# A change to a kernel

A Trainium2 kernel in raw Bass. Each change is traced through the code before it is run; then its result is given, and at the end why.

## The inputs

The reference program's inputs, by name, type and shape:

~~~text
x: float32 [12500, 64]
src: int32 [212500]
dst: int32 [212500]
edge_type_4: int32 [212500]
edge_weight: float32 [212500]
L0_gnn_W: float32 [4, 64, 64]
L0_gnn_b: float32 [4, 64]
L0_gnn_w_ih: float32 [192, 64]
L0_gnn_w_hh: float32 [192, 64]
L0_gnn_b_ih: float32 [192]
L0_gnn_b_hh: float32 [192]
L1_gnn_W1a: float32 [64, 128]
L1_gnn_b1a: float32 [128]
L1_gnn_W1b: float32 [128, 128]
L1_gnn_b1b: float32 [128]
L1_gnn_W2a: float32 [128, 128]
L1_gnn_b2a: float32 [128]
L1_gnn_W2b: float32 [128, 64]
L1_gnn_b2b: float32 [64]
L2_gnn_W: float32 [64, 64]
L2_gnn_b: float32 [64]
L2_gnn_gamma: float32 [64]
L2_gnn_beta: float32 [64]
L3_gnn_W_self: float32 [64, 64]
L3_gnn_b_self: float32 [64]
L3_gnn_W_neigh: float32 [64, 64]
L3_gnn_b_neigh: float32 [64]
~~~

## The kernel

This version passes the check below. Parts that the changes do not touch are left out, as marked.

~~~python
import concourse.bass as bass
from concourse import mybir
from contextlib import ExitStack
N = 12500
H = 64
E = 212500
K = 4
HID = 128
P = 128
NT = -(-N // P)
NP = NT * P
LAST = N - (NT - 1) * P
RING = 64
GROUP = 8
BLOCK = 32
TP = -(-E // (P * RING)) * RING
B = 4
FULL = E // (P * B)
TR = TP // P
ROUNDS = TP // RING
OHS = 16
OHS_W = 8
CREDIT = 32
STORED = 16
AHEAD = OHS_W
PB = 2
NPB = NT // PB
FS = 4
EDGES_AT = 4
STEPS = 4
GIN1, GIN2, GCN, SAGE = 4, 5, 6, 7
PASSES = 8
EPS = 1e-5
CH = 14
NCH = NT // CH
NO_NODE = 20000
def build(nc, x, src, dst, edge_type, edge_weight, g_W, g_b, g_w_ih, g_w_hh, g_b_ih, g_b_hh,
          W1a, b1a, W1b, b1b, W2a, b2a, W2b, b2b, gcn_W, gcn_b, gamma, beta,
          W_self, b_self, W_neigh, b_neigh, out):
    fp32, bf16, i32, i16 = mybir.dt.float32, mybir.dt.bfloat16, mybir.dt.int32, mybir.dt.int16
    ALU, ACT, AX = mybir.AluOpType, mybir.ActivationFunctionType, mybir.AxisListType
    ds = bass.ds
    typed = [nc.dram_tensor(f"typed_table{i}", [NP * K, 3 * H], bf16) for i in range(2)]
    gin1_table = nc.dram_tensor("gin1_table", [NP, 3 * H], bf16)
    gin2_table = nc.dram_tensor("gin2_table", [NP, 3 * HID], bf16)
    gcn_table = nc.dram_tensor("gcn_table", [NP, 3 * H], bf16)
    sage_table = nc.dram_tensor("sage_table", [NP, 3 * H], bf16)
    tables = [typed[0], typed[1], typed[0], typed[1], gin1_table, gin2_table, gcn_table, sage_table]
    def width(p):
        return HID if p == GIN2 else H
    ctx = ExitStack()
    with ctx:
        def sb(name, shape, dt):
            return ctx.enter_context(nc.sbuf_tensor(name, shape, dt))
        def bank(name):
            return ctx.enter_context(nc.psum_tensor(name, [P, 512], fp32))
        def sem(name):
            return ctx.enter_context(nc.semaphore(name))
        x_all = sb("x_all", [P, NT, H], fp32)
        h_all = sb("h_all", [P, NT, H], fp32)
        big = sb("big", [P, NT * P], fp32)
        ring = sb("ring", [P, RING * 3 * H], bf16)
        onehot = sb("onehot", [P, max(OHS, 3 * OHS_W) * B * P], bf16)
        onehot_edge = sb("onehot_edge", [P, 3 * B * P], bf16)
        typed_idx = sb("typed_idx", [P, TP], i32)
        src_idx = sb("src_idx", [P, TP], i32)
        dst_id = sb("dst_id", [P, TP], i16)
        w_f = sb("w_f", [P, TP], fp32)
        idx_stage = sb("idx_stage", [P, 2, BLOCK], i32)
        zeros = sb("zeros", [P, 3 * HID], bf16)
        zero_row = sb("zero_row", [P, H], fp32)
        ones_bf = sb("ones_bf", [P, 1], bf16)
# ... lines 73 to 80 left out
        mask_last = sb("mask_last", [P, 1], fp32)
        first_ids = sb("first_ids", [P, P, B], i16)
        node_ids = sb("node_ids", [P, P, B], i16)
        matches = sb("matches", [P, P, B], bf16)
        open_col = sb("open_col", [P, 1], fp32)
        first_open = sb("first_open", [1, NT + 2], i32)
        ahead_end = sb("ahead_end", [1, NT + 1], i32)
        count = sb("count", [P, NT], fp32)
        inv_count = sb("inv_count", [P, NT], fp32)
        deg_rsqrt = sb("deg_rsqrt", [P, NT], fp32)
        agg_sum = sb("agg_sum", [P, HID], fp32)
        aggT = sb("aggT", [H + 1, P], fp32)
        aggT_wide = sb("aggT_wide", [P, P], fp32)
# ... lines 94 to 151 left out
        at_x = at_rest + 2 * PB * K * H
        first_x = ring_f[:, at_x:at_x + 2 * (PB + 1) * H].rearrange("p (b n) -> p b n", b=2)
        at_T = at_x + 2 * (PB + 1) * H
        firstT = ring_f[0:H + 1, at_T:at_T + 2 * PB * P].rearrange("p (b n) -> p b n", b=2)
        ps_agg, ps_count, ps_T, ps_gates = bank("ps_agg"), bank("ps_count"), bank("ps_T"), bank("ps_gates")
        ps_typed, ps_u, ps_v, ps_T2 = bank("ps_typed"), bank("ps_u"), bank("ps_v"), bank("ps_T2")
        loaded = sem("loaded")
        edges_loaded = sem("edges_loaded")
        x_loaded = sem("x_loaded")
        state_loaded = sem("state_loaded")
        pads_set = sem("pads_set")
        consts_made = sem("consts_made")
        dve_consts = sem("dve_consts")
# ... lines 165 to 180 left out
        edge_ready = sem("edge_ready")
# ... lines 182 to 191 left out
        agg_ready = sem("agg_ready")
# ... lines 193 to 245 left out
        EDGE_ROWS = E // TP
        EDGE_REST = E - EDGE_ROWS * TP
        LOADS = 25
        ALL_LOADED = 16 * LOADS
        @block.sync
        def _(sp):
            def load_x(to, done):
                sp.dma_start(to[:, 0:NT - 1, :],
                             x[0:(NT - 1) * P, :].rearrange("(d p) f -> p d f", p=P)).then_inc(done, 16)
                sp.dma_start(to[0:LAST, NT - 1, :], x[(NT - 1) * P:N, :]).then_inc(done, 16)
# ... lines 256 to 268 left out
                    def store_first(b, q):
                        sp.wait_ge(first_lo, b + 1)
                        sp.dma_start(typed[0].ap().rearrange("(n k) f -> n (k f)", k=K)[ds(b * PB * P, PB * P), :]
                                     .rearrange("(t p) f -> p t f", p=P),
                                     first_stage[:, q, :].rearrange("p (t f) -> p t f", t=PB)
                                     ).then_inc(first_written[q], 16)
                    def store_some(a, b):
                        with sp.Fori(a, b) as i:
                            for q in range(FS):
                                store_first(i * FS + q, q)
# ... lines 279 to 283 left out
                def stage_block(b, half):
                    sp.dma_start(idx_stage[:, half, :], idx[:, ds(b * BLOCK, BLOCK)]
                                 ).then_inc(idx_staged[half], 16)
                def relay(i, g):
                    sp.wait_ge(group_landed[g], (i + 1 + ROUNDS * p) * 16 * GROUP)
                    sp.sem_inc(gathered, GROUP // B)
# ... lines 290 to 308 left out
        def _(pool):
# ... lines 310 to 339 left out
            def copy_first(b, q):
                nc.gpsimd.tensor_copy(first_x[:, q, 0:PB * H],
                                      x_all[:, ds(b * PB, PB), :].rearrange("p t f -> p (t f)")
                                      ).then_inc(first_copied, 1)
            def keep_first(b, q):
                pool.wait_ge(firstT_copied, b + 1)
                pool.sem_inc(pool_go, 1)
                nc.gpsimd.tensor_copy(featT[:, ds(b * PB * P, PB * P)], firstT[0:H, q, :]).then_inc(first_kept, 1)
# ... lines 348 to 360 left out
            for p in range(PASSES):
# ... lines 362 to 387 left out
                if p == GCN:
                    def rest_of(c):
                        return squares.rearrange("p (d f) -> p d f", f=H)[:, c * CH:(c + 1) * CH, :]
                    pool.wait_ge(bn_scale, 1)
                    for c in range(NCH):
                        hc = h_all[:, c * CH:(c + 1) * CH, :]
                        nc.gpsimd.tensor_tensor(hc, hc, gamma_all[:, :].rearrange("p (o f) -> p o f", o=1)
                                                .to_broadcast([P, CH, H]), ALU.mult).then_inc(ch_scaled, 1)
                    for c in range(NCH + 1):
                        if c < NCH:
# ... lines 398 to 406 left out
        def _(pe):
# ... lines 408 to 419 left out
            def typed_rows(p, d):
                pe.wait_ge(row_ready, NT * p + 1 + d)
                nc.tensor.transpose(ps_T2[:, 0:P], row_new[:, :], ident[:, :]).then_inc(rowT_ready, 1)
                pe.wait_ge(rowT_copied, NT * p + 1 + d)
                nc.tensor.matmul(ps_typed[:, 0:K * H], hT_new[:, :], typed_w[:, :],
                                 start=True, stop=True).then_inc(typed_ready, 1)
            first_T, first_M = (ps_T, ps_T2), (ps_typed, ps_gates)
            def turn_first(b, q, warm):
                pe.wait_ge(first_copied, b + 1)
                if warm:
                    pe.wait_ge(firstT_copied, b - 1)
                for t in range(PB):
                    last = nc.tensor.transpose(first_T[q][:, t * P:(t + 1) * P],
                                               first_x[:, q, t * H:t * H + P], ident[:, :])
                last.then_inc(firstT_ready, 1)
            def type_first(b, q, warm):
                pe.wait_ge(firstT_copied, b + 1)
                if warm:
                    pe.wait_ge(first_left, b - 1)
                for t in range(PB):
                    last = nc.tensor.matmul(first_M[q][:, t * K * H:(t + 1) * K * H], firstT[:, q, t * P:(t + 1) * P],
                                            typed_w[:, :], start=True, stop=True)
                last.then_inc(first_typed, 1)
            def lay_out_edges():
                pe.wait_ge(edges_linear, 1)
                turn = [ps_u, ps_v]
                for j in range(TR):
                    if j >= 2:
                        pe.wait_ge(edges_copied, j - 1)
                    for a, t in enumerate((src_lin, typed_lin, dst_lin, w_lin)):
                        last = nc.tensor.transpose(turn[j % 2][:, a * P:(a + 1) * P], t[:, j * P:(j + 1) * P],
                                                   ident[:, :])
                    last.then_inc(edges_turned, 1)
            turn_first(0, 0, False)
            turn_first(1, 1, False)
# ... lines 455 to 475 left out
            pe.wait_ge(open_ready, 1)
            for p in range(PASSES):
                F3 = 3 * width(p)
                slots = RING * H // width(p)
                parts = 3 if p == SAGE else 1
                oh_slots = OHS_W if p == SAGE else OHS
                def batch_product(onehots, g, last):
                    row0 = pe.snap((g % (slots // B)) * (B * F3))
                    for k in range(parts * B):
                        end = last and k == parts * B - 1
                        oh = onehots(k // B).rearrange("p (n b) -> p b n", b=B)[:, k % B, :]
                        if p == 0:
                            nc.tensor.matmul(ps_count[:, 0:1], oh, ones_bf[:, :], start=False, stop=end)
                        ins = nc.tensor.matmul(ps_agg[:, 0:F3], oh, ring[:, ds(row0 + (k % B) * F3, F3)],
                                               start=False, stop=end)
                    return ins
                def node_tile(d):
                    lo = pe.value_load(first_open[0:1, ds(d, 1)], min_val=0, max_val=FULL)
                    hi = pe.value_load(first_open[0:1, ds(d + 1, 1)], min_val=0, max_val=FULL)
                    nc.tensor.matmul(ps_agg[:, 0:F3], zeros[:, 0:P], zeros[:, 0:F3], start=True, stop=False)
                    if p == 0:
                        nc.tensor.matmul(ps_count[:, 0:1], zeros[:, 0:P], zeros[:, 0:1], start=True, stop=False)
                    with pe.If(lo < hi):
                        with pe.Fori(lo, hi) as g:
                            pe.wait_ge(onehot_ready, g + (1 + FULL * p))
                            pe.wait_ge(gathered, g + (1 + TP // B * p))
                            slot = pe.snap((g % oh_slots) * (parts * B * P))
                            batch_product(lambda a: onehot[:, ds(slot + a * (B * P), B * P)], g, False
                                          ).then_inc(batch_used, 1)
                    pe.wait_ge(edge_ready, d + (1 + (NT + 1) * p))
                    pe.wait_ge(gathered, hi + (1 + TP // B * p))
                    batch_product(lambda a: onehot_edge[:, a * B * P:(a + 1) * B * P], hi, True).then_inc(agg_ready, 1)
                    here = NT * p + 1
                    if p == SAGE:
                        pe.wait_ge(x_cur_ready, d + 1)
                        nc.tensor.transpose(ps_T2[:, 0:P], row_new[:, :], ident[:, :]).then_inc(xT_ready, 1)
                    pe.wait_ge(sum_ready, here + d)
                    nc.tensor.transpose(ps_T[:, 0:P], agg_sum[:, :], ident[:, :]).then_inc(aggT_ready, 1)
                    if p < STEPS:
                        pe.wait_ge(hT_cur_ready, here + d)
# ... lines 516 to 518 left out
                        nc.tensor.matmul(ps_gates[:, 0:4 * H], aggT[:, :], gate_in_w[:, :],
                                         start=False, stop=True).then_inc(gates_ready, 1)
                        if p < STEPS - 1:
                            typed_rows(p, d)
                    elif p in (GIN1, GIN2):
# ... lines 524 to 532 left out
                        O = HID if p == GIN1 else H
                        nc.tensor.matmul(ps_v[:, 0:O], uT[:, :], (w1b if p == GIN1 else w2b)[:, :],
                                         start=True, stop=False)
                        nc.tensor.matmul(ps_v[:, 0:O], ones_row[:, :], b1b_row if p == GIN1 else b2b_row,
                                         start=False, stop=True).then_inc(v_ready, 1)
                    elif p == GCN:
                        pe.wait_ge(aggT_copied, here + d)
                        nc.tensor.matmul(ps_u[:, 0:H], aggT[0:H, :], gcn_w[:, :],
                                         start=True, stop=True).then_inc(o_ready, 1)
                        pe.wait_ge(relu_done, d + 1)
                        last_tile = isinstance(d, int)
                        if not last_tile:
                            nc.tensor.matmul(ps_count[:, 0:H], ones_mean[:, :],
                                             h_all[:, ds(d, 1), :].rearrange("p o f -> p (o f)"),
                                             start=False, stop=False)
                        else:
                            nc.tensor.matmul(ps_count[:, 0:H], mean_last[:, :], h_all[:, d, :],
                                             start=False, stop=True).then_inc(bn_mean, 1)
                    else:
                        pe.wait_ge(xT_copied, d + 1)
                        nc.tensor.matmul(ps_v[:, 0:H], hT_new[0:H, :], self_wT[:, :], start=True, stop=False)
                        nc.tensor.matmul(ps_v[:, 0:H], ones_row[:, :], b_self_row, start=False, stop=False)
                        nc.tensor.matmul(ps_v[:, 0:H], ones_row[:, :], b_neigh_row, start=False, stop=False)
                        pe.wait_ge(aggT_copied, here + d)
                        nc.tensor.matmul(ps_v[:, 0:H], aggT[0:H, :], neigh_wT[:, :],
                                         start=False, stop=True).then_inc(o_ready, 1)
                if p == GCN:
                    nc.tensor.matmul(ps_count[:, 0:H], ones_mean[:, :], zero_row[:, :], start=True, stop=False)
                if p < GCN:
                    with pe.Fori(0, NT) as d:
                        node_tile(d)
                else:
                    with pe.Fori(0, NT - 1) as d:
                        node_tile(d)
                    node_tile(NT - 1)
                if p == GCN:
                    cols, part = CH * H, CH * H // 2
                    for c in range(NCH):
                        pe.wait_ge(bn_squared, c + 1)
                        for k in range(2):
                            last = nc.tensor.matmul(ps_u[:, 0:part], ones_mean[:, :],
                                                    squares[:, c * cols + k * part:c * cols + (k + 1) * part],
                                                    start=c + k == 0, stop=c == NCH - 1 and k == 1)
                    last.then_inc(bn_var, 1)
        @block.scalar
        def _(act):
# ... lines 579 to 604 left out
            def split_and_store(p, d, source, groups, W, table_rows):
                at = NT * p + d
                hi, mid = stage_parts(groups, W)[0:2]
                act.wait_ge(table_written, at * 16 + STORED)
                act.activation(hi, source, ACT.Copy).then_inc(hi_ready, 1)
                act.wait_ge(rest_ready, at + 1)
                act.activation(mid, rest[:, 0:groups * W].rearrange("p (k w) -> p k w", k=groups), ACT.Copy
                               ).then_inc(mid_ready, 1)
                act.wait_ge(lo_ready, at + 1)
                act.dma_start(table_rows, stage_flat[:, 0:3 * W * groups]).then_inc(table_written, 16)
            stage_flat = stage[:, :, :].rearrange("p k n -> p (k n)")
            def stage_parts(groups, W):
                v = stage_flat[:, 0:3 * W * groups].rearrange("p (k a w) -> p k a w", k=groups, a=3)
                return [v[:, :, a, :] for a in range(3)]
            def typed_rows(p, d):
                at = NT * p + 1
                act.wait_ge(rowT_ready, at + d)
                act.activation(hT_new[0:H, :], ps_T2[0:H, 0:P], ACT.Copy).then_inc(rowT_copied, 1)
                act.activation(featT[:, ds(d * P, P)], ps_T2[0:H, 0:P], ACT.Copy)
                act.wait_ge(typed_ready, at + d)
                to = typed[(p + 1) % 2].ap().rearrange("(n k) f -> n (k f)", k=K)[ds(d * P, P), :]
                split_and_store(p, d, ps_typed[:, 0:K * H].rearrange("p (k w) -> p k w", k=K), K, H, to)
            first_T, first_M = (ps_T, ps_T2), (ps_typed, ps_gates)
            def first_part(t, a):
                return t.rearrange("p (k a w) -> p k a w", k=PB * K, a=3)[:, :, a, :]
            def copy_firstT(b, q, warm):
                act.wait_ge(firstT_ready, b + 1)
                if warm:
                    act.wait_ge(first_kept, b - 1)
                act.activation(firstT[0:H, q, :], first_T[q][0:H, 0:PB * P], ACT.Copy).then_inc(firstT_copied, 1)
            def hi_first(b, q, s, round_):
                act.wait_ge(first_typed, b + 1)
                if round_ is not None:
                    act.wait_ge(first_written[s], round_ * 16)
                act.activation(first_part(first_stage[:, s, :], 0),
                               first_M[q][:, :].rearrange("p (k w) -> p k w", w=H), ACT.Copy).then_inc(first_hi, 1)
            def mid_first(b, q, s):
                act.wait_ge(first_left, b + 1)
                act.activation(first_part(first_stage[:, s, :], 1),
                               first_rest[:, q, :].rearrange("p (k w) -> p k w", w=H), ACT.Copy
                               ).then_inc(first_mid, 1)
# ... lines 646 to 662 left out
            def layernorm_root(k, d):
                act.wait_ge(var_ready, NT * k + 1 + d)
                act.activation(std[:, 0:1], moments[:, 1:2], ACT.Sqrt, bias=eps_col[:, :]).then_inc(std_ready, 1)
            for p in range(PASSES):
                here = NT * p + 1
                if p == 1:
                    act.wait_ge(deg_ready, 1)
                    act.activation(deg_rsqrt[:, :], std[:, :], ACT.Sqrt).then_inc(deg_root, 1)
                def node_tile(d):
                    if p < STEPS:
                        act.activation(hT_cur[0:H, :], featT[:, ds(d * P, P)], ACT.Copy
                                       ).then_inc(hT_cur_ready, 1)
                    if p == SAGE:
                        act.activation(row_new[:, 0:H], x_all[:, ds(d, 1), :].rearrange("p o f -> p (o f)"), ACT.Copy
                                       ).then_inc(x_cur_ready, 1)
                        act.wait_ge(xT_ready, d + 1)
                        act.activation(hT_new[0:H, :], ps_T2[0:H, 0:P], ACT.Copy).then_inc(xT_copied, 1)
                    act.wait_ge(aggT_ready, here + d)
                    if p == GIN2:
                        act.activation(aggT_wide[:, :], ps_T[:, 0:P], ACT.Copy).then_inc(aggT_copied, 1)
                    else:
                        act.activation(aggT[0:H, :], ps_T[0:H, 0:P], ACT.Copy).then_inc(aggT_copied, 1)
                    if p < STEPS:
                        act.wait_ge(gates_ready, here + d)
                        act.activation(gates[:, :], ps_gates[:, 0:2 * H], ACT.Tanh, scale=0.5
                                       ).then_inc(sig_ready, 1)
                        act.wait_ge(cand_ready, here + d)
                        act.activation(cand_act[:, :], cand[:, :], ACT.Tanh).then_inc(tanh_ready, 1)
                        if p < STEPS - 1:
                            typed_rows(p, d)
                        else:
                            layernorm_root(0, d)
                            act.wait_ge(source_ready, d + 1)
                            split_and_store(p, d, row_new[:, 0:H].rearrange("p (k w) -> p k w", k=1), 1, H,
                                            gin1_table.ap()[ds(d * P, P), :])
                    elif p in (GIN1, GIN2):
                        base = NT * (p - GIN1) + 1
                        act.wait_ge(u_ready, base + d)
                        act.activation(uT[:, :], ps_u[:, 0:P], ACT.Relu,
                                       bias=(b1a_col if p == GIN1 else b2a_col)[:, :]).then_inc(u_copied, 1)
                        act.wait_ge(v_ready, base + d)
                        if p == GIN1:
                            act.activation(row_new[:, :], ps_v[:, 0:HID], ACT.Relu).then_inc(v_copied, 1)
                            act.drain()
                            split_and_store(p, d, row_new[:, :].rearrange("p (k w) -> p k w", k=1), 1, HID,
                                            gin2_table.ap()[ds(d * P, P), :])
                        else:
                            act.activation(v_row[:, :], ps_v[:, 0:H], ACT.Relu).then_inc(v_copied, 1)
                            layernorm_root(1, d)
                            act.wait_ge(source_ready, NT + 1 + d)
                            split_and_store(p, d, row_new[:, 0:H].rearrange("p (k w) -> p k w", k=1), 1, H,
                                            gcn_table.ap()[ds(d * P, P), :])
                    elif p == GCN:
                        act.wait_ge(o_biased, d + 1)
                        act.activation(h_all[:, ds(d, 1), :].rearrange("p o f -> p (o f)"), o_row[:, :], ACT.Relu
                                       ).then_inc(relu_done, 1)
                    else:
                        layernorm_root(2, d)
                        act.wait_ge(out_ready, d + 1)
                        if isinstance(d, int):
                            act.dma_start(out[d * P:N, :], out_row[0:LAST, :]).then_inc(out_written, 16)
                        else:
                            act.dma_start(out[ds(d * P, P), :], out_row[:, :]).then_inc(out_written, 16)
                        act.wait_ge(out_written, d * 16 + 16)
# ... lines 727 to 736 left out
                    def chunk(c):
                        sq = squares.rearrange("p (d f) -> p d f", f=H)[:, c * CH:(c + 1) * CH, :]
                        return (h_all[:, c * CH:(c + 1) * CH, :], sq, x_all[:, c * CH:(c + 1) * CH, :],
                                ring_stage[:, c % 4])
# ... lines 741 to 746 left out
                    def square(c):
                        hc, sq, xc, st = chunk(c)
                        act.wait_ge(ch_centred, c + 1)
                        act.activation(sq, hc, ACT.Square).then_inc(ch_squared, 1)
                    def root(c):
                        act.wait_ge(ch_var, c + 1)
                        act.activation(std[:, c * CH:(c + 1) * CH], ln_rstd[:, c * CH:(c + 1) * CH], ACT.Sqrt,
                                       bias=eps_col[:, :], scale=1.0 / H).then_inc(ch_std, 1)
                    def high(c):
                        hc, sq, xc, st = chunk(c)
                        act.wait_ge(ch_done, c + 1)
                        if c >= 4:
                            act.wait_ge(sage_written[c % 4], 16)
                        act.activation(st[:, :, 0:H], xc, ACT.Copy).then_inc(ch_hi, 1)
                    def middle(c):
                        hc, sq, xc, st = chunk(c)
                        act.wait_ge(ch_rest, c + 1)
                        act.activation(st[:, :, H:2 * H], sq, ACT.Copy).then_inc(ch_mid, 1)
# ... lines 765 to 773 left out
        def _(dve):
# ... lines 775 to 788 left out
            v.tensor_copy(self_wT[:, :], ps_gates[0:H, 2 * P:2 * P + H])
            v.tensor_copy(neigh_wT[:, :], ps_gates[0:H, 3 * P:3 * P + H]).then_inc(w_copied, 1)
            def first_part(t, a):
                return t.rearrange("p (k a w) -> p k a w", k=PB * K, a=3)[:, :, a, :]
            def rest_first(b, q, s):
                dve.wait_ge(first_hi, b + 1)
                v.tensor_tensor(first_rest[:, q, :].rearrange("p (k w) -> p k w", w=H),
                                (ps_typed, ps_gates)[q][:, :].rearrange("p (k w) -> p k w", w=H),
                                first_part(first_stage[:, s, :], 0), ALU.subtract).then_inc(first_left, 1)
            def lo_first(b, q, s):
                dve.wait_ge(first_mid, b + 1)
                v.tensor_tensor(first_part(first_stage[:, s, :], 2),
                                first_rest[:, q, :].rearrange("p (k w) -> p k w", w=H),
                                first_part(first_stage[:, s, :], 1), ALU.subtract).then_inc(first_lo, 1)
            def lay_out_edges():
# ... lines 804 to 809 left out
                for j in range(TR):
                    dve.wait_ge(edges_turned, j + 1)
                    for a, to in enumerate((src_idx, typed_idx, dst_id, dst_f, w_f)):
                        last = v.tensor_copy(to[:, :].rearrange("e (p j) -> e j p", j=TR)[:, j, :],
                                             turn[j % 2][:, (0, 1, 2, 2, 3)[a] * P:((0, 1, 2, 2, 3)[a] + 1) * P])
                    last.then_inc(edges_copied, 1)
            for lo, hi in ((0, EDGES_AT), (EDGES_AT, NPB // FS)):
                with dve.Fori(lo, hi) as i:
# ... lines 818 to 826 left out
            dve.drain()
            v.reduce_sum(open_col[0:NT, :], below, axis=AX.X).then_inc(open_counted, 1)
            dve.wait_ge(open_turned, 1)
            v.tensor_copy(first_open[0:1, 1:NT + 1], ps_count[0:1, 0:NT])
            v.tensor_copy(first_open[0:1, NT + 1:NT + 2], ps_count[0:1, NT - 1:NT])
            dve.drain()
            v.tensor_scalar(ahead_end[:, :], first_open[:, 0:NT + 1], float(AHEAD), None, ALU.add)
            dve.drain()
            v.tensor_tensor(ahead_end[:, :], ahead_end[:, :], first_open[:, 1:NT + 2], ALU.min)
            dve.drain().then_inc(open_ready, 1)
            dve.wait_ge(open_ready, 1)
            stage_flat = stage[:, :, :].rearrange("p k n -> p (k n)")
            def split(p, d, source, groups, W):
                at = NT * p + 1
                parts = stage_flat[:, 0:3 * W * groups].rearrange("p (k a w) -> p k a w", k=groups, a=3)
                r = rest[:, 0:groups * W].rearrange("p (k w) -> p k w", k=groups)
                dve.wait_ge(hi_ready, at + d)
                v.tensor_tensor(r, source, parts[:, :, 0, :], ALU.subtract).then_inc(rest_ready, 1)
                dve.wait_ge(mid_ready, at + d)
                v.tensor_tensor(parts[:, :, 2, :], r, parts[:, :, 1, :], ALU.subtract).then_inc(lo_ready, 1)
            def typed_rows(p, d):
                split(p, d, ps_typed[:, 0:K * H].rearrange("p (k w) -> p k w", k=K), K, H)
            def tile(t, d):
                return t[:, ds(d, 1), :].rearrange("p o f -> p (o f)")
            def layernorm(k, d, to):
                dve.drain()
                v.bn_stats(stats6[:, :], y_row[:, :])
                dve.drain()
                v.bn_aggr(moments[:, :], stats6[:, :]).then_inc(var_ready, 1)
                dve.wait_ge(std_ready, NT * k + 1 + d)
                v.reciprocal(rstd[:, :], std[:, 0:1])
                dve.drain()
                return v.tensor_scalar(to, y_row[:, :], moments[:, 0:1], rstd[:, :], ALU.subtract, ALU.mult)
            dve.wait_ge(x_loaded, 32)
            dve.wait_ge(state_loaded, 16)
            for p in range(PASSES):
                W = width(p)
                if p == 1:
                    v.tensor_scalar(inv_count[:, :], count[:, :], 1.0, None, ALU.max)
                    v.tensor_scalar(std[:, :], count[:, :], 1.0, 1.0, ALU.add, ALU.max).then_inc(deg_ready, 1)
                    dve.drain()
                    v.reciprocal(inv_count[:, :], inv_count[:, :])
# ... lines 869 to 880 left out
                oh_slots = OHS_W if p == SAGE else OHS
                def make_onehots(to, g):
                    there = dst_id[:, ds(g * B, B)].rearrange("p (o b) -> p o b", o=1).to_broadcast([P, P, B])
                    if p < SAGE:
                        return v.tensor_tensor(to.rearrange("p (n b) -> p n b", b=B), node_ids[:, :, :], there,
                                               ALU.is_equal)
                    dve.drain()
                    v.tensor_tensor(matches[:, :, :], node_ids[:, :, :], there, ALU.is_equal)
                    dve.drain()
                    for a in range(3):
                        w = w_parts[:, a, :][:, ds(g * B, B)].rearrange("p (o b) -> p o b", o=1)
                        last = v.tensor_tensor(to[:, a * B * P:(a + 1) * B * P].rearrange("p (n b) -> p n b", b=B),
                                               matches[:, :, :], w.to_broadcast([P, P, B]), ALU.mult)
                    return last
                def full_onehots(lo, hi):
                    with dve.If(lo < hi):
                        with dve.Fori(lo, hi) as g:
                            if p == SAGE:
                                dve.wait_ge(batch_used, g + (FULL * p + CREDIT - oh_slots + 1))
                                dve.sem_inc(dve_go, 1)
                            else:
                                dve.wait_ge(batch_used, g + (FULL * p + CREDIT - oh_slots + 1))
                            slot = dve.snap((g % oh_slots) * (parts * B * P))
                            make_onehots(onehot[:, ds(slot, parts * B * P)], g).then_inc(onehot_ready, 1)
                def open_of(row, d):
                    return dve.value_load(row[0:1, ds(d, 1)], min_val=0, max_val=FULL)
                def onehots_ahead(d):
                    v.tensor_scalar(node_ids[:, :, :], node_ids[:, :, :], float(P), None, ALU.add)
                    dve.drain()
                    full_onehots(open_of(first_open, d), open_of(ahead_end, d))
                    make_onehots(onehot_edge[:, 0:parts * B * P], open_of(first_open, d + 1)
                                 ).then_inc(edge_ready, 1)
                v.tensor_copy(node_ids[:, :, :], first_ids[:, :, :])
                dve.drain()
                onehots_ahead(0)
                def node_tile(d):
                    full_onehots(open_of(ahead_end, d), open_of(first_open, d + 1))
                    here = NT * p + 1
                    dve.wait_ge(agg_ready, here + d)
                    if p == 0:
                        v.tensor_copy(count[:, ds(d, 1)], ps_count[:, 0:1])
                    if p == SAGE:
                        by_count = inv_count[:, ds(d, 1)]
                        v.tensor_scalar(agg_sum[:, 0:W], ps_agg[:, 2 * W:3 * W], by_count, None, ALU.mult)
                        for part in (1, 0):
                            dve.drain()
                            last = v.scalar_tensor_tensor(out=agg_sum[:, 0:W], in0=ps_agg[:, part * W:(part + 1) * W],
                                                          scalar=by_count, in1=agg_sum[:, 0:W],
                                                          op0=ALU.mult, op1=ALU.add)
                    else:
                        v.tensor_copy(agg_sum[:, 0:W], ps_agg[:, 2 * W:3 * W])
                        for part in (1, 0):
                            dve.drain()
                            last = v.tensor_tensor(agg_sum[:, 0:W], ps_agg[:, part * W:(part + 1) * W],
                                                   agg_sum[:, 0:W], ALU.add)
                    if p in (GIN1, GIN2):
                        dve.drain()
                        last = v.tensor_tensor(agg_sum[:, 0:W], agg_sum[:, 0:W],
                                               tile(x_all if p == GIN1 else gin_h, d), ALU.add)
                    if p == GCN:
                        dve.drain()
                        last = v.scalar_tensor_tensor(out=agg_sum[:, 0:H], in0=tile(x_all, d),
                                                      scalar=deg_rsqrt[:, ds(d, 1)], in1=agg_sum[:, 0:H],
                                                      op0=ALU.mult, op1=ALU.add)
                    last.then_inc(sum_ready, 1)
                    if p == GCN:
                        dve.drain()
                        v.tensor_tensor(tile(x_all, d), tile(x_all, d), beta_all[:, :], ALU.add)
                    if p in (GIN1, GIN2, SAGE):
                        onehots_ahead(d + 1)
                    if p < STEPS:
                        dve.wait_ge(sig_ready, here + d)
                        v.scalar_tensor_tensor(out=cand[:, :], in0=gates[:, 0:H], scalar=1.0,
                                               in1=ps_gates[:, 3 * H:4 * H], op0=ALU.add, op1=ALU.mult)
                        dve.drain()
                        v.scalar_tensor_tensor(out=cand[:, :], in0=cand[:, :], scalar=0.5,
# ... lines 957 to 964 left out
                        def new_state(to):
                            return v.scalar_tensor_tensor(out=to, in0=diff[:, :], scalar=0.5, in1=cand_act[:, :],
                                                          op0=ALU.mult, op1=ALU.add)
                        if p < STEPS - 1:
                            new_state(row_new[:, 0:H]).then_inc(row_ready, 1)
                            dve.drain()
                            v.tensor_copy(tile(h_all, d), row_new[:, 0:H])
                            onehots_ahead(d + 1)
                            typed_rows(p, d)
                        else:
                            new_state(y_row[:, :])
                            dve.drain()
                            v.tensor_tensor(y_row[:, :], y_row[:, :], tile(x_all, d), ALU.add)
                            onehots_ahead(d + 1)
                            layernorm(0, d, row_new[:, 0:H]).then_inc(source_ready, 1)
                            dve.drain()
                            v.tensor_copy(tile(x_all, d), row_new[:, 0:H])
                            split(p, d, row_new[:, 0:H].rearrange("p (k w) -> p k w", k=1), 1, H)
                    elif p == GIN1:
                        dve.wait_ge(v_copied, d + 1)
# ... lines 985 to 995 left out
                        split(p, d, row_new[:, 0:H].rearrange("p (k w) -> p k w", k=1), 1, H)
                    elif p == GCN:
                        dve.wait_ge(o_ready, d + 1)
                        v.scalar_tensor_tensor(out=o_row[:, :], in0=ps_u[:, 0:H], scalar=deg_rsqrt[:, ds(d, 1)],
                                               in1=gcn_b_all[:, :], op0=ALU.mult, op1=ALU.add
                                               ).then_inc(o_biased, 1)
                        onehots_ahead(d + 1)
                        dve.wait_ge(relu_done, d + 1)
                    else:
                        dve.wait_ge(o_ready, NT + 1 + d)
                        v.tensor_tensor(y_row[:, :], ps_v[:, 0:H], tile(x_all, d), ALU.add)
                        layernorm(2, d, out_row[:, :]).then_inc(out_ready, 1)
                if p < GCN:
                    with dve.Fori(0, NT) as d:
                        node_tile(d)
                else:
                    with dve.Fori(0, NT - 1) as d:
                        node_tile(d)
                    node_tile(NT - 1)
                if p == GCN:
                    def over(t, n):
                        return t[:, :].rearrange("p (o f) -> p o f", o=1).to_broadcast([P, n, H])
                    def chunk(c):
                        sq = squares.rearrange("p (d f) -> p d f", f=H)[:, c * CH:(c + 1) * CH, :]
                        return (h_all[:, c * CH:(c + 1) * CH, :], sq, x_all[:, c * CH:(c + 1) * CH, :],
                                ring_stage[:, c % 4])
                    def per_node(t, c):
                        return t[:, c * CH:(c + 1) * CH].rearrange("p (d o) -> p d o", o=1).to_broadcast([P, CH, H])
# ... lines 1024 to 1026 left out
                    for c in range(NCH):
                        hc, sq, xc, st = chunk(c)
                        last = v.tensor_tensor(hc, hc, over(mean_all, CH), ALU.subtract)
                        if c == NCH - 1:
                            dve.drain()
                            last = v.tensor_scalar(h_all[:, NT - 1, :], h_all[:, NT - 1, :], mask_last[:, :], None,
                                                   ALU.mult)
                        last.then_inc(bn_centred, 1)
                    dve.wait_ge(bn_var, 1)
                    v.tensor_reduce(out=var_all[:, :], in_=ps_u[:, 0:CH * H // 2].rearrange("p (g c) -> p c g", c=H),
                                    axis=AX.X, op=ALU.add).then_inc(bn_var_copied, 1)
                    dve.wait_ge(bn_std, 1)
                    v.reciprocal(var_all[:, :], var_all[:, :])
# ... lines 1040 to 1042 left out
                    def centre(c):
                        hc, sq, xc, st = chunk(c)
                        dve.drain()
                        dve.wait_ge(ch_scaled, c + 1)
                        v.tensor_tensor(hc, hc, xc, ALU.add)
                        dve.drain()
                        v.reduce_sum(ln_sum[:, c * CH:(c + 1) * CH], hc, axis=AX.X)
                        dve.drain()
                        v.tensor_scalar(ln_sum[:, c * CH:(c + 1) * CH], ln_sum[:, c * CH:(c + 1) * CH], 1.0 / H, None,
                                        ALU.mult)
                        dve.drain()
                        v.tensor_tensor(hc, hc, per_node(ln_sum, c), ALU.subtract).then_inc(ch_centred, 1)
                    def scale(c):
                        hc, sq, xc, st = chunk(c)
                        dve.wait_ge(ch_squared, c + 1)
                        v.reduce_sum(ln_rstd[:, c * CH:(c + 1) * CH], sq, axis=AX.X).then_inc(ch_var, 1)
                        dve.wait_ge(ch_std, c + 1)
                        v.reciprocal(ln_rstd[:, c * CH:(c + 1) * CH], std[:, c * CH:(c + 1) * CH])
                        dve.drain()
                        v.tensor_tensor(xc, hc, per_node(ln_rstd, c), ALU.mult).then_inc(ch_done, 1)
                    for c in range(NCH + 1):
                        if c < NCH:
# ... lines 1065 to 1067 left out
_INS = ['x', 'src', 'dst', 'edge_type_4', 'edge_weight', 'L0_gnn_W', 'L0_gnn_b', 'L0_gnn_w_ih', 'L0_gnn_w_hh',
# ... lines 1069 to 1071 left out
def kernel(**inputs):
# ... lines 1073 to 1078 left out
    for name in _INS:
        a = _np.ascontiguousarray(inputs[name])
        arrays[f"in_{name}"] = a
        args.append(nc.dram_tensor(f"in_{name}", a.shape, _mybir.dt.from_np(a.dtype), kind="ExternalInput").ap())
    out = nc.dram_tensor("out_0", (N, H), _mybir.dt.float32, kind="ExternalOutput").ap()
# ... lines 1084 to 1087 left out
~~~

## The check

Each version is built for the chip and then run in the instruction-level simulator with its race detector on. The run must end, and the outputs must be finite and agree with the reference within bounds. A version can fail by a data race, a semaphore race, a deadlock, NaN or inf, wrong values, a read of memory that it has not written, or a refusal by the build. The simulator fills memory that was never written with NaN and refuses most reads of bytes that still belong to an earlier tile.

## Change 1, to the kernel above

~~~diff
--- before.py
+++ after.py
@@ -22,7 +22,6 @@
 OHS_W = 8
 CREDIT = 32
 STORED = 16
-AHEAD = OHS_W
 PB = 2
 NPB = NT // PB
 FS = 4
@@ -61,7 +60,7 @@
         big = sb("big", [P, NT * P], fp32)
         ring = sb("ring", [P, RING * 3 * H], bf16)
         onehot = sb("onehot", [P, max(OHS, 3 * OHS_W) * B * P], bf16)
-        onehot_edge = sb("onehot_edge", [P, 3 * B * P], bf16)
+        onehot_edge = [sb(f"onehot_edge{i}", [P, 3 * B * P], bf16) for i in range(2)]
         typed_idx = sb("typed_idx", [P, TP], i32)
         src_idx = sb("src_idx", [P, TP], i32)
         dst_id = sb("dst_id", [P, TP], i16)
@@ -84,7 +83,6 @@
         matches = sb("matches", [P, P, B], bf16)
         open_col = sb("open_col", [P, 1], fp32)
         first_open = sb("first_open", [1, NT + 2], i32)
-        ahead_end = sb("ahead_end", [1, NT + 1], i32)
         count = sb("count", [P, NT], fp32)
         inv_count = sb("inv_count", [P, NT], fp32)
         deg_rsqrt = sb("deg_rsqrt", [P, NT], fp32)
@@ -155,6 +153,8 @@
         firstT = ring_f[0:H + 1, at_T:at_T + 2 * PB * P].rearrange("p (b n) -> p b n", b=2)
         ps_agg, ps_count, ps_T, ps_gates = bank("ps_agg"), bank("ps_count"), bank("ps_T"), bank("ps_gates")
         ps_typed, ps_u, ps_v, ps_T2 = bank("ps_typed"), bank("ps_u"), bank("ps_v"), bank("ps_T2")
+        def agg_bank(p, q):
+            return ps_agg if q == 0 else ps_u if p < STEPS else ps_gates
         loaded = sem("loaded")
         edges_loaded = sem("edges_loaded")
         x_loaded = sem("x_loaded")
@@ -479,32 +479,34 @@
                 slots = RING * H // width(p)
                 parts = 3 if p == SAGE else 1
                 oh_slots = OHS_W if p == SAGE else OHS
-                def batch_product(onehots, g, last):
+                def batch_product(onehots, g, last, q):
                     row0 = pe.snap((g % (slots // B)) * (B * F3))
                     for k in range(parts * B):
                         end = last and k == parts * B - 1
                         oh = onehots(k // B).rearrange("p (n b) -> p b n", b=B)[:, k % B, :]
                         if p == 0:
-                            nc.tensor.matmul(ps_count[:, 0:1], oh, ones_bf[:, :], start=False, stop=end)
-                        ins = nc.tensor.matmul(ps_agg[:, 0:F3], oh, ring[:, ds(row0 + (k % B) * F3, F3)],
+                            nc.tensor.matmul(ps_count[:, q:q + 1], oh, ones_bf[:, :], start=False, stop=end)
+                        ins = nc.tensor.matmul(agg_bank(p, q)[:, 0:F3], oh, ring[:, ds(row0 + (k % B) * F3, F3)],
                                                start=False, stop=end)
                     return ins
-                def node_tile(d):
+                def add_up(d, q):
                     lo = pe.value_load(first_open[0:1, ds(d, 1)], min_val=0, max_val=FULL)
                     hi = pe.value_load(first_open[0:1, ds(d + 1, 1)], min_val=0, max_val=FULL)
-                    nc.tensor.matmul(ps_agg[:, 0:F3], zeros[:, 0:P], zeros[:, 0:F3], start=True, stop=False)
+                    nc.tensor.matmul(agg_bank(p, q)[:, 0:F3], zeros[:, 0:P], zeros[:, 0:F3], start=True, stop=False)
                     if p == 0:
-                        nc.tensor.matmul(ps_count[:, 0:1], zeros[:, 0:P], zeros[:, 0:1], start=True, stop=False)
+                        nc.tensor.matmul(ps_count[:, q:q + 1], zeros[:, 0:P], zeros[:, 0:1], start=True, stop=False)
                     with pe.If(lo < hi):
                         with pe.Fori(lo, hi) as g:
                             pe.wait_ge(onehot_ready, g + (1 + FULL * p))
                             pe.wait_ge(gathered, g + (1 + TP // B * p))
                             slot = pe.snap((g % oh_slots) * (parts * B * P))
-                            batch_product(lambda a: onehot[:, ds(slot + a * (B * P), B * P)], g, False
+                            batch_product(lambda a: onehot[:, ds(slot + a * (B * P), B * P)], g, False, q
                                           ).then_inc(batch_used, 1)
-                    pe.wait_ge(edge_ready, d + (1 + (NT + 1) * p))
+                    pe.wait_ge(edge_ready, d + (1 + NT * p))
                     pe.wait_ge(gathered, hi + (1 + TP // B * p))
-                    batch_product(lambda a: onehot_edge[:, a * B * P:(a + 1) * B * P], hi, True).then_inc(agg_ready, 1)
+                    batch_product(lambda a: onehot_edge[q][:, a * B * P:(a + 1) * B * P], hi, True, q
+                                  ).then_inc(agg_ready, 1)
+                def finish(d):
                     here = NT * p + 1
                     if p == SAGE:
                         pe.wait_ge(x_cur_ready, d + 1)
@@ -540,7 +542,7 @@
                         nc.tensor.matmul(ps_u[:, 0:H], aggT[0:H, :], gcn_w[:, :],
                                          start=True, stop=True).then_inc(o_ready, 1)
                         pe.wait_ge(relu_done, d + 1)
-                        last_tile = isinstance(d, int)
+                        last_tile = isinstance(d, int) and d == NT - 1
                         if not last_tile:
                             nc.tensor.matmul(ps_count[:, 0:H], ones_mean[:, :],
                                              h_all[:, ds(d, 1), :].rearrange("p o f -> p (o f)"),
@@ -558,13 +560,15 @@
                                          start=False, stop=True).then_inc(o_ready, 1)
                 if p == GCN:
                     nc.tensor.matmul(ps_count[:, 0:H], ones_mean[:, :], zero_row[:, :], start=True, stop=False)
-                if p < GCN:
-                    with pe.Fori(0, NT) as d:
-                        node_tile(d)
-                else:
-                    with pe.Fori(0, NT - 1) as d:
-                        node_tile(d)
-                    node_tile(NT - 1)
+                add_up(0, 0)
+                with pe.Fori(0, NT // 2 - 1) as i:
+                    add_up(i * 2 + 1, 1)
+                    finish(i * 2)
+                    add_up(i * 2 + 2, 0)
+                    finish(i * 2 + 1)
+                add_up(NT - 1, 1)
+                finish(NT - 2)
+                finish(NT - 1)
                 if p == GCN:
                     cols, part = CH * H, CH * H // 2
                     for c in range(NCH):
@@ -830,9 +834,6 @@
             v.tensor_copy(first_open[0:1, 1:NT + 1], ps_count[0:1, 0:NT])
             v.tensor_copy(first_open[0:1, NT + 1:NT + 2], ps_count[0:1, NT - 1:NT])
             dve.drain()
-            v.tensor_scalar(ahead_end[:, :], first_open[:, 0:NT + 1], float(AHEAD), None, ALU.add)
-            dve.drain()
-            v.tensor_tensor(ahead_end[:, :], ahead_end[:, :], first_open[:, 1:NT + 2], ALU.min)
             dve.drain().then_inc(open_ready, 1)
             dve.wait_ge(open_ready, 1)
             stage_flat = stage[:, :, :].rearrange("p k n -> p (k n)")
@@ -904,34 +905,33 @@
                             make_onehots(onehot[:, ds(slot, parts * B * P)], g).then_inc(onehot_ready, 1)
                 def open_of(row, d):
                     return dve.value_load(row[0:1, ds(d, 1)], min_val=0, max_val=FULL)
-                def onehots_ahead(d):
+                def tile_onehots(d, q):
                     v.tensor_scalar(node_ids[:, :, :], node_ids[:, :, :], float(P), None, ALU.add)
                     dve.drain()
-                    full_onehots(open_of(first_open, d), open_of(ahead_end, d))
-                    make_onehots(onehot_edge[:, 0:parts * B * P], open_of(first_open, d + 1)
+                    full_onehots(open_of(first_open, d), open_of(first_open, d + 1))
+                    make_onehots(onehot_edge[q][:, 0:parts * B * P], open_of(first_open, d + 1)
                                  ).then_inc(edge_ready, 1)
                 v.tensor_copy(node_ids[:, :, :], first_ids[:, :, :])
                 dve.drain()
-                onehots_ahead(0)
-                def node_tile(d):
-                    full_onehots(open_of(ahead_end, d), open_of(first_open, d + 1))
+                def finish(d, q):
+                    ps_sum = agg_bank(p, q)
                     here = NT * p + 1
                     dve.wait_ge(agg_ready, here + d)
                     if p == 0:
-                        v.tensor_copy(count[:, ds(d, 1)], ps_count[:, 0:1])
+                        v.tensor_copy(count[:, ds(d, 1)], ps_count[:, q:q + 1])
                     if p == SAGE:
                         by_count = inv_count[:, ds(d, 1)]
-                        v.tensor_scalar(agg_sum[:, 0:W], ps_agg[:, 2 * W:3 * W], by_count, None, ALU.mult)
+                        v.tensor_scalar(agg_sum[:, 0:W], ps_sum[:, 2 * W:3 * W], by_count, None, ALU.mult)
                         for part in (1, 0):
                             dve.drain()
-                            last = v.scalar_tensor_tensor(out=agg_sum[:, 0:W], in0=ps_agg[:, part * W:(part + 1) * W],
+                            last = v.scalar_tensor_tensor(out=agg_sum[:, 0:W], in0=ps_sum[:, part * W:(part + 1) * W],
                                                           scalar=by_count, in1=agg_sum[:, 0:W],
                                                           op0=ALU.mult, op1=ALU.add)
                     else:
-                        v.tensor_copy(agg_sum[:, 0:W], ps_agg[:, 2 * W:3 * W])
+                        v.tensor_copy(agg_sum[:, 0:W], ps_sum[:, 2 * W:3 * W])
                         for part in (1, 0):
                             dve.drain()
-                            last = v.tensor_tensor(agg_sum[:, 0:W], ps_agg[:, part * W:(part + 1) * W],
+                            last = v.tensor_tensor(agg_sum[:, 0:W], ps_sum[:, part * W:(part + 1) * W],
                                                    agg_sum[:, 0:W], ALU.add)
                     if p in (GIN1, GIN2):
                         dve.drain()
@@ -946,8 +946,6 @@
                     if p == GCN:
                         dve.drain()
                         v.tensor_tensor(tile(x_all, d), tile(x_all, d), beta_all[:, :], ALU.add)
-                    if p in (GIN1, GIN2, SAGE):
-                        onehots_ahead(d + 1)
                     if p < STEPS:
                         dve.wait_ge(sig_ready, here + d)
                         v.scalar_tensor_tensor(out=cand[:, :], in0=gates[:, 0:H], scalar=1.0,
@@ -969,13 +967,11 @@
                             new_state(row_new[:, 0:H]).then_inc(row_ready, 1)
                             dve.drain()
                             v.tensor_copy(tile(h_all, d), row_new[:, 0:H])
-                            onehots_ahead(d + 1)
                             typed_rows(p, d)
                         else:
                             new_state(y_row[:, :])
                             dve.drain()
                             v.tensor_tensor(y_row[:, :], y_row[:, :], tile(x_all, d), ALU.add)
-                            onehots_ahead(d + 1)
                             layernorm(0, d, row_new[:, 0:H]).then_inc(source_ready, 1)
                             dve.drain()
                             v.tensor_copy(tile(x_all, d), row_new[:, 0:H])
@@ -999,19 +995,20 @@
                         v.scalar_tensor_tensor(out=o_row[:, :], in0=ps_u[:, 0:H], scalar=deg_rsqrt[:, ds(d, 1)],
                                                in1=gcn_b_all[:, :], op0=ALU.mult, op1=ALU.add
                                                ).then_inc(o_biased, 1)
-                        onehots_ahead(d + 1)
                         dve.wait_ge(relu_done, d + 1)
                     else:
                         dve.wait_ge(o_ready, NT + 1 + d)
                         v.tensor_tensor(y_row[:, :], ps_v[:, 0:H], tile(x_all, d), ALU.add)
                         layernorm(2, d, out_row[:, :]).then_inc(out_ready, 1)
-                if p < GCN:
-                    with dve.Fori(0, NT) as d:
-                        node_tile(d)
-                else:
-                    with dve.Fori(0, NT - 1) as d:
-                        node_tile(d)
-                    node_tile(NT - 1)
+                tile_onehots(0, 0)
+                with dve.Fori(0, NT // 2 - 1) as i:
+                    tile_onehots(i * 2 + 1, 1)
+                    finish(i * 2, 0)
+                    tile_onehots(i * 2 + 2, 0)
+                    finish(i * 2 + 1, 1)
+                tile_onehots(NT - 1, 1)
+                finish(NT - 2, 0)
+                finish(NT - 1, 1)
                 if p == GCN:
                     def over(t, n):
                         return t[:, :].rearrange("p (o f) -> p o f", o=1).to_broadcast([P, n, H])
~~~

### Trace

**Step 1. The hunks in order.**
- `AHEAD` goes, and `onehot_edge` becomes two SBUF tensors.
- `ahead_end` goes.
- `agg_bank(p, q)` is new: `ps_agg` for q = 0; for q = 1, `ps_u` when p < 4, else `ps_gates`.
- `batch_product` takes q, and its count goes to `ps_count[:, q:q + 1]`.
- PE `node_tile` splits into `add_up(d, q)` and `finish(d)`; the `edge_ready` target becomes `d + (1 + NT * p)`.
- `last_tile` also requires `d == NT - 1`.
- The PE loop becomes a two-tile pipeline.
- DVE drops the two ops that made `ahead_end`.
- `onehots_ahead` becomes `tile_onehots(d, q)`; DVE `finish(d, q)` reads `agg_bank(p, q)` and count column q.
- Four inner `onehots_ahead(d + 1)` calls go, and the DVE loop takes the PE loop's shape.

**Step 2. Do the loops cover every tile?**
NT = ceil(12500/128) = 98, so `Fori(0, NT // 2 - 1)` runs i = 0..47. Before it comes tile 0. Trip 0 adds 1, finishes 0, adds 2, finishes 1. Trip 24 adds 49, finishes 48, adds 50, finishes 49. Trip 47 adds 95, finishes 94, adds 96, finishes 95. The tail adds 97 and finishes 96 and 97. Each tile is added and finished once, even tiles with q = 0 and odd tiles with q = 1. DVE has the same sequence.

**Step 3. Does the `edge_ready` count agree?**
`tile_onehots` runs for d = 0..97, which is 98 increments per pass. Pass 0 tile 0 waits for 1, tile 97 for 98, and pass 1 tile 0 for 99. The former NT + 1 counted a call for tile 98 that is gone. The printed waits agree. FULL = 212500 // 512 = 415 batches per pass, and `onehot_ready` still gains 415: tile d makes first_open[d] to first_open[d+1] in one range where two adjoining ranges stood.

**Step 4. Can DVE overwrite an edge one-hot in use?**
`tile_onehots(2, 0)` writes `onehot_edge[0]`, last read by `add_up(0, 0)`. DVE ran `finish(0, 0)` before it, with `dve.wait_ge(agg_ready, here + d)`, target 1. The edge product increments that on its last matmul, and matmuls complete in order. Tile 3 follows `finish(1, 1)` likewise, and a new pass follows both tail finishes. That wait closes it.

**Step 5. Can the full one-hots deadlock?**
DVE in `tile_onehots(d + 1)` waits for `batch_used` to free slot g - 16 (g - 8 in SAGE). PE may be in `finish(d - 1)`, whose DVE events were issued in DVE's own `finish(d - 1)`, earlier on its queue. PE then enters `add_up(d + 1)`, which consumes batch by batch. With a tile of more than 16 batches, DVE waits for PE's first products while PE has their one-hots. No circular wait appears. The pool's gather waits are left out.

**Step 6. Are the second accumulation banks free?**
In passes 0 to 3 q = 1 uses `ps_u`. The earlier users are edge turns, and PE waits for `open_ready` before pass 0, which DVE raises after those copies. In passes 4 to 7 it uses `ps_gates`, while GIN and GCN use `ps_u`, `ps_v` and `ps_T`. At the turn to pass 4, `add_up(1, 1)` first touches `ps_gates` after PE has waited for `edge_ready` of tile 0 in pass 4. DVE raised that after finishing pass 3 tile 97, whose gate reads and the `sig_ready` wait came before. The widest output is 3 * 128 = 384 fp32, within a 512-value bank. These banks alternate cleanly: bank q is restarted for d + 2 only after PE `finish(d)` passed `sum_ready` of d.

**Step 7. Is the count given the same separation?**
In pass 0 both counts lie in the one bank `ps_count`, in columns 0 and 1. The first question is the accumulation bits. `add_up(1, 1)` issues `nc.tensor.matmul(ps_count[:, q:q + 1], zeros[:, 0:P], zeros[:, 0:1], start=True, stop=False)`. By the Trainium skill's "PSUM — Partial Sum Buffer" this clears written bits over the whole 2 KiB bank in the quadrants written, but not data. Column 0's group ended with tile 0's edge batch, so its sum survives. The numeric value closes.

**Step 8. Can the read of column 0 meet a write of column 1?**
DVE tile 0: `tile_onehots(1, 1)` raises `edge_ready` to 2, then `dve.wait_ge(agg_ready, here + d)` with target 1, then `v.tensor_copy(count[:, ds(d, 1)], ps_count[:, q:q + 1])` with q = 0. PE: `add_up(0, 0)` raises `agg_ready` to 1 and goes straight into `add_up(1, 1)`. There it writes `ps_count[:, 1:2]` with zeros, then in every batch product, four times per batch. Its waits in that stretch are `onehot_ready`, `gathered` and `edge_ready` at 2.

All DVE increments behind those waits precede the copy in DVE order. PE's next wait on work after the copy is `sum_ready` in `finish(0)`, after all of `add_up(1, 1)`. In the other direction, DVE waits only for `agg_ready` 1, not 2. So neither side orders the copy against tile 1's count matmuls.

The timing brings them together. Raising `edge_ready` to 2 releases PE into the edge product, whose first instruction writes `ps_count[:, 1:2]`, while DVE's next tensor op is the copy. Tile 2 repeats this with columns swapped: `add_up(2, 0)` writes column 0 while DVE `finish(1, 1)` reads column 1. The tail has it once more, with tile 97 against the read for 96.

The same skill page says that a TensorE write and a VectorE read on one bank and quadrant at once collide, disjoint columns included, and asks for a semaphore guard by bank. Both operands span all 128 partitions, so all four quadrants are shared. The old loop did not have this: PE began the next tile's count only after `sum_ready`, which DVE raised after the count copy.

**Step 9. Remaining places.**
GCN's mean in `ps_count` is accumulated by PE alone during the tiles. `finish(NT - 2)` is called with the integer 96; the new `d == NT - 1` sends it through `ones_mean` without stop, and 97 through `mean_last`. ACT's tile order is unchanged in the printed lines. `agg_sum` for d + 1 is written after DVE's later waits in `finish(d)`, which follow the transpose. SBUF grows by 3072 - 396 bytes net; the total cannot be formed because allocations are left out.

**Step 10. Weighing.**
The counts, slots, edge buffers and sum banks hold. The unguarded pair in pass 0 is present at every handover from tile to tile, and `edge_ready` releases both sides almost together. It comes in the first pass, before any output could be compared. The forecast is a PSUM bank conflict on `ps_count` between DVE's count copy and PE's count matmuls for the next tile. The remaining doubt is whether the detector judges this bank by columns, and whether space suffices.

Verdict before the run: it fails with a data race (chance of passing: 9 in 100).

### Result

The version failed with a data race.

~~~text
PsumBankConflict: PSUM bank conflict (core 0): PE WRITE(ps_count) and the earlier DVE READ(ps_count) both use PSUM bank 1, partitions 0-31, and nothing orders them: the earlier instruction is DVE instruction #194 and engine PE is only synchronized with DVE instructions through #187.
Prior Instruction I-8693 : DVE TensorCopy out=[dt.float32@count_set:R[DVE_tmp_8696][[98, 128], [1, 1]]] in=[dt.float32@ps_count_set:[[512, 128], [1, 1]]] 
Current Instruction I-3182 :  PE Matmult out=[dt.float32@ps_count_set+1:[[512, 128], [1, 1]]] in=[dt.bfloat16@zeros_set:[[384, 128], [1, 1]], dt.bfloat16@zeros_set:[[384, 128], [1, 128]]] start_tensor_calc=True stop_tensor_calc=False tile_size=(128, 128) tile_position=(0, 0) 
~~~

## Trying a fix

Step 8 found this: DVE #194 is the count copy, the PE matmul at `ps_count_set+1` restarts the odd tile's count, and PE knows DVE only through #187. The two counts need separate banks; `ps_v`, idle in the printed lines of pass 0, keeps the overlap.

~~~diff
--- before.py
+++ after.py
@@ -156,4 +156,6 @@
         def agg_bank(p, q):
             return ps_agg if q == 0 else ps_u if p < STEPS else ps_gates
+        def count_bank(q):
+            return ps_count if q == 0 else ps_v
         loaded = sem("loaded")
         edges_loaded = sem("edges_loaded")
@@ -486,5 +488,5 @@
                         oh = onehots(k // B).rearrange("p (n b) -> p b n", b=B)[:, k % B, :]
                         if p == 0:
-                            nc.tensor.matmul(ps_count[:, q:q + 1], oh, ones_bf[:, :], start=False, stop=end)
+                            nc.tensor.matmul(count_bank(q)[:, 0:1], oh, ones_bf[:, :], start=False, stop=end)
                         ins = nc.tensor.matmul(agg_bank(p, q)[:, 0:F3], oh, ring[:, ds(row0 + (k % B) * F3, F3)],
                                                start=False, stop=end)
@@ -495,5 +497,5 @@
                     nc.tensor.matmul(agg_bank(p, q)[:, 0:F3], zeros[:, 0:P], zeros[:, 0:F3], start=True, stop=False)
                     if p == 0:
-                        nc.tensor.matmul(ps_count[:, q:q + 1], zeros[:, 0:P], zeros[:, 0:1], start=True, stop=False)
+                        nc.tensor.matmul(count_bank(q)[:, 0:1], zeros[:, 0:P], zeros[:, 0:1], start=True, stop=False)
                     with pe.If(lo < hi):
                         with pe.Fori(lo, hi) as g:
@@ -919,5 +921,5 @@
                     dve.wait_ge(agg_ready, here + d)
                     if p == 0:
-                        v.tensor_copy(count[:, ds(d, 1)], ps_count[:, q:q + 1])
+                        v.tensor_copy(count[:, ds(d, 1)], count_bank(q)[:, 0:1])
                     if p == SAGE:
                         by_count = inv_count[:, ds(d, 1)]
~~~

Each count bank is restarted for tile d + 2 only after PE passes `sum_ready` of tile d, which DVE raises after the count copy. The edge turns in `ps_v` end before `open_ready`, and GIN1 restarts that bank. No space is added. The risks are a left-out use of `ps_v` in the first pass, and a later fault among the gather waits that this early stop hid; both look less likely than a pass. Chance of passing: 80 in 100.

The patched version passed the check.

The run confirms that separate banks end the conflict and that no later fault stops the check. The patch cures the fault: PE still adds up tile d + 1 while DVE finishes tile d, with no wait added and no part of the change given up; it costs `ps_v` in pass 0. That no left-out line uses `ps_v` then was a guess, with which the pass agrees. The patched version was not run on a chip.

## Why change 1 failed

The rule that decides the case, in the message and in the Trainium skill's "PSUM — Partial Sum Buffer", is that conflicts go by bank and quadrant, disjoint columns included. Before the change, `pe.wait_ge(sum_ready, here + d)` stood between DVE's count copy and the next tile's opening matmul.

On a chip, overlap raises `PSUM_COLLISION` and can corrupt the count read (not run).

The trace in hindsight. The forecast of the trace was right, and step 8 decided it. That step dwelt on the edge product, but it also listed the zero write, which is the instruction the message names.

One statement in step 10 is false: "`edge_ready` releases both sides almost together". DVE never waits for `edge_ready`; its copy is released by `agg_ready`, while PE's opening matmul has no wait for that copy in front of it, and for tile 1 no wait at all after `agg_ready`.

The result settles step 10's doubts: the checker goes by bank, not by columns, and space sufficed, since the build reached simulation. Step 5 left the pool's gather waits unseen; the patched version ran to its end with them.

To carry over. When an accumulation is double-buffered across tiles, keep every PSUM result of the next tile, a small side result such as a count included, out of any bank and quadrant that another engine may still be reading for this tile, or order the two with a wait. Separate columns of one bank do not separate PE's next write from DVE's read once the wait between them has moved later.
